# A change to a kernel

A Trainium2 kernel in Tile for eight cores. Each change is traced through the code before it is run; then its result is given, and at the end why.

## The inputs

From the reference program:

~~~python
kernel_name = 'mk_adj_preln_d1_adj_r2_3937d6'
_drawn_inputs = setup_float32
def setup_float32(seed: int=0):
    np.random.seed(seed)
    _w = jnp.asarray
    def _rec_inputs():
        import jax
        import jax.numpy as jnp
        _gk = jax.random.key(0)
        x = 7.22e-05 + 1 * jax.random.normal(jax.random.fold_in(_gk, 1), (8, 2048, 128), jnp.float32)
        _a = jax.random.bernoulli(jax.random.fold_in(_gk, 2), 0.000976562, (2048, 2048))
        _a = jnp.logical_or(_a, jnp.swapaxes(_a, -1, -2))
        _a = jnp.logical_or(_a, jnp.eye(2048, dtype=bool))
        _af = _a.astype(jnp.float32)
        _af = _af * jax.random.uniform(jax.random.fold_in(_gk, 3), (2048, 2048), jnp.float32, 0.05, 0.119748)
        adj = _af
        return (x, adj)
    x, adj = _rec_inputs()
    def _L0_gnn_setup():
        import jax, jax.numpy as jnp
        import numpy as np
        B, N, F_IN, F_OUT = (8, 2048, 128, 128)
        key = jax.random.key(0)
        k1, k2, k3 = jax.random.split(key, 3)
        H = jax.random.normal(k1, (B, N, F_IN), dtype=jnp.float32)
        W = jax.random.normal(k2, (F_IN, F_OUT), dtype=jnp.float32) * (1.0 / np.sqrt(F_IN))
        A = jax.random.normal(k3, (N, N), dtype=jnp.float32) * (1.414 * np.sqrt(2.0 / (N + N)))
        return {'H': H, 'W': W, 'A': A}
    _L0_gnn_all = _L0_gnn_setup()
    _L0_gnn_in = {k: v for k, v in _L0_gnn_all.items() if k in ('W',)}
    del _L0_gnn_all
    return {'x': x, 'adj': adj, 'L0_gnn_W': _L0_gnn_in['W']}
def setup_float32(seed=0):
    import zlib
    import numpy as np
    out = dict(_drawn_inputs(seed))
    spreads = {}
    factors = {}
    for name, (base, spread) in spreads.items():
        noise = np.random.default_rng([zlib.crc32(name.encode()), seed]).standard_normal(out[name].shape)
        drawn = base * np.exp(spread * noise) if base else spread * noise
        out[name] = jnp.asarray(drawn.astype(out[name].dtype))
    for name, factor in factors.items():
        out[name] = (out[name] * factor).astype(out[name].dtype)
    return out
def setup_inputs():
    return {k: jnp.asarray(v).astype(jnp.bfloat16) for k, v in setup_float32(0).items()}
~~~

## The kernel

This version passes the check below.

~~~python
from concourse import bass, mybir
from concourse.libnrt import ArmIdentity, get_dma_mask_from_physical
from concourse.masks import make_identity
F32 = mybir.dt.float32
BF = mybir.dt.bfloat16
ALU = mybir.AluOpType
ACT = mybir.ActivationFunctionType
AX = mybir.AxisListType
ET = mybir.EngineType
B, N, F = 8, 2048, 128
NR = 8
NB = N // NR
T = 16
EPS = 1e-5
N_ARMS = 512
WARM1 = 20
WARM2 = 12
TINY = 2e-35
def input_shard_spec():
    return {"x": (None, ("core_a", "core_b", "hbm"), None)}
def _chip_of(arm):
    base = arm.logical - arm.logical % 8
    chip = {}
    for k in range(N_ARMS):
        a = ArmIdentity(k, n=N_ARMS)
        if base <= a.logical < base + 8 and a.node_id_4 == arm.node_id_4:
            chip[a.logical - base] = a.pa
    assert len(chip) == 8 and all(p.rid == arm.pa.rid for p in chip.values())
    return chip
def _plan():
    plan = {}
    for k in range(N_ARMS):
        arm = ArmIdentity(k, n=N_ARMS)
        chip = _chip_of(arm)
        masks = {r: get_dma_mask_from_physical(chip[r].phys, chip[0].phys) for r in range(1, NR)}
        plan[arm.logical, arm.node_id_4] = (arm.logical % 8, chip[0], masks)
    return plan
PLAN = _plan()
def kernel(tc, ins, outs):
    nc = tc.nc
    x, adj, W = ins["x"], ins["adj"], ins["L0_gnn_W"]
    out = outs[0]
    from contextlib import ExitStack
    with ExitStack() as st:
        pool = st.enter_context(tc.sbuf_pool(name="sb", bufs=1))
        psa = st.enter_context(tc.psum_pool(name="psa", bufs=6))
        psb = st.enter_context(tc.psum_pool(name="psb", bufs=2))
        tmpp = st.enter_context(tc.sbuf_pool(name="tmpp", bufs=3))
        def bank():
            return psa.tile([128, 512], F32, name="bank")
        def side():
            return psb.tile([128, 512], F32, name="side")
        H = [pool.tile([128, T, F], BF, name=f"H{b}") for b in range(B)]
        G = [pool.tile([128, NR, 2 * F], BF, name=f"G{b}") for b in range(B - 1)]
        O = [pool.tile([128, 2 * F], BF, name=f"O{b}") for b in range(B - 1)]
        G7 = [pool.tile([64, NR, 2 * F], BF, name=f"G7{h}") for h in range(2)]
        O7 = [pool.tile([128, F], BF, name=f"O7{h}") for h in range(2)]
        PA = pool.tile([128, NR, T], F32, name="PA")
        tcc = st.enter_context(
            tc.collective(
                replica_groups=[list(range(8))],
                shared_outs=[h[:] for h in H] + [g[:] for g in G + G7] + [PA[:]],
                sems=20,
            )
        )
        sem_d, sem_lh, sem_lo = tcc.sems[17:20]
        xs = pool.tile([128, B, 2, F], BF, name="xs")
        xf = xs[:].rearrange("p b j f -> p b (j f)")
        xv = x[:, :, :].rearrange("b (p j) f -> p b (j f)", j=2)
        for k in range(2):
            nc.scalar.dma_start(out=xf[:, 2 * k : 2 * k + 2, :], in_=xv[:, 2 * k : 2 * k + 2, :])
        w = pool.tile([F, F], BF, name="w")
        nc.scalar.dma_start(out=w[:], in_=W[:, :])
        p_sp = nc.sync.partition_id()
        p_dve = nc.vector.partition_id()
        acol = pool.tile([128, T, NB], BF, name="acol")
        arow = [pool.tile([128, N], BF, name=f"arow{i}") for i in range(2)]
        acol_src = adj[:, bass.ds(p_sp * NB, NB)].rearrange("(p t) n -> p t n", t=T)
        for i in range(2):
            nc.sync.dma_start(out=arow[i][:], in_=adj[bass.ds(p_sp * NB + 128 * i, 128), :])
        CUTS = tuple(range(0, T + 2, 2))
        for lo, hi in zip(CUTS, CUTS[1:]):
            nc.sync.dma_start(out=acol[:, lo:hi, :], in_=acol_src[:, lo:hi, :])
        nc.sync.dma_start(out=xf[:, 4:8, :], in_=xv[:, 4:8, :])
        st.enter_context(tc.manual_schedule(engines={ET.DVE, ET.PE, ET.Activation, ET.Pool}))
        ident = pool.tile([128, 128], BF, name="ident")
        make_identity(nc, ident[:])
        perm = pool.tile([128, 2, 2, 128], BF, name="perm")
        nc.gpsimd.memset(perm[:], 0.0)
        for j in range(2):
            nc.gpsimd.tensor_copy(
                out=perm[:, :, j, 64 * j : 64 * j + 64], in_=ident[:].rearrange("p (k h) -> p h k", h=2)
            )
        junk = pool.tile([128, 256], BF, name="junk")
        nc.vector.memset(junk[:], 0.0)
        def warm(n, ps):
            for _ in range(n):
                nc.tensor.matmul(ps[:, 0:NB], junk[:, 0:128], junk[:], start=True, stop=True)
        epst = pool.tile([128, 1], F32, name="epst")
        nc.vector.memset(epst[:], EPS)
        tiny = pool.tile([128, 1], F32, name="tiny")
        nc.vector.memset(tiny[:], TINY)
        dummy = pool.tile([128, 1], F32, name="dummy")
        nc.scalar.activation(out=dummy[:], in_=epst[:], func=ACT.Sqrt)
        sel = pool.tile([128, NB], BF, name="sel")
        for j in range(2):
            nc.vector.tensor_copy(
                out=sel[:, 128 * j : 128 * j + 128].rearrange("k (q e) -> k q e", e=8),
                in_=ident[:, bass.ds(p_dve * 16, 16)].unsqueeze(2).to_broadcast([128, 16, 8]),
            )
        neg = pool.tile([128, 8], F32, name="neg")
        nc.vector.tensor_reduce(
            out=neg[:], in_=ident[:].rearrange("p (q e) -> p e q", e=8), axis=AX.X, op=ALU.add, negate=True
        )
        neg7 = pool.tile([128, 4, 2], F32, name="neg7")
        nc.vector.tensor_reduce(
            out=neg7[:], in_=ident[:].rearrange("p (j q e) -> p e j q", j=2, e=4), axis=AX.X, op=ALU.add, negate=True
        )
        x7 = pool.tile([128, 2, F], BF, name="x7")
        hw7 = pool.tile([128, 2, F], BF, name="hw7")
        warm(WARM1, side())
        stt = pool.tile([128, 2 * B, 6], F32, name="stats")
        small = {n: pool.tile([128, 2 * B], F32, name=n) for n in ("mean", "df", "v4", "rs")}
        c = pool.tile([128, B, 2, F], BF, name="c")
        cT = pool.tile([128, B, NB], BF, name="cT")
        hw = pool.tile([128, B, 2, F], BF, name="hw")
        def stats(b, j):
            nc.vector.bn_stats(out=stt[:, 2 * b + j, :], in_=xs[:, b, j, :])
        def moments(b, stage):
            mean, df, v4, _ = [small[n][:, 2 * b : 2 * b + 4] for n in ("mean", "df", "v4", "rs")]
            q = stt[:, 2 * b : 2 * b + 4, :]
            if stage == 0:
                nc.vector.tensor_tensor(out=df, in0=q[:, :, 1], in1=q[:, :, 4], op=ALU.subtract)
                nc.vector.tensor_tensor(out=v4, in0=q[:, :, 2], in1=q[:, :, 5], op=ALU.add)
                nc.vector.tensor_tensor(out=mean, in0=q[:, :, 1], in1=q[:, :, 4], op=ALU.add)
            elif stage == 1:
                nc.vector.tensor_tensor(out=df, in0=df, in1=df, op=ALU.mult)
                nc.vector.tensor_scalar(out=mean, in0=mean, scalar1=-0.5, scalar2=None, op0=ALU.mult)
            elif stage == 3:
                nc.vector.tensor_tensor(out=mean, in0=q[:, :, 1], in1=q[:, :, 4], op=ALU.add)
                nc.vector.tensor_scalar(out=mean, in0=mean, scalar1=-0.5, scalar2=None, op0=ALU.mult)
            else:
                nc.vector.scalar_tensor_tensor(out=v4, in0=v4, scalar=4.0 / F, in1=df, op0=ALU.mult, op1=ALU.add)
        def variance(b):
            df, v4 = [small[n][:, 2 * b : 2 * b + 4] for n in ("df", "v4")]
            q = stt[:, 2 * b : 2 * b + 4, :]
            nc.gpsimd.tensor_tensor(out=df, in0=q[:, :, 1], in1=q[:, :, 4], op=ALU.subtract)
            nc.gpsimd.tensor_tensor(out=v4, in0=q[:, :, 2], in1=q[:, :, 5], op=ALU.add)
            nc.gpsimd.tensor_tensor(out=df, in0=df, in1=df, op=ALU.mult)
            nc.gpsimd.tensor_scalar(out=v4, in0=v4, scalar1=4.0 / F, scalar2=None, op0=ALU.mult)
            nc.gpsimd.tensor_tensor(out=v4, in0=v4, in1=df, op=ALU.add)
        def deviation(b):
            v4 = small["v4"][:, 2 * b : 2 * b + 4]
            nc.scalar.activation(out=v4, in_=v4, func=ACT.Sqrt, bias=epst[:], scale=0.25)
        def inverse(b):
            nc.vector.reciprocal(out=small["rs"][:, 2 * b : 2 * b + 4], in_=small["v4"][:, 2 * b : 2 * b + 4])
        def normalize(b, j, eng):
            k = 2 * b + j
            eng.tensor_scalar(
                out=c[:, b, j, :], in0=xs[:, b, j, :], scalar1=small["mean"][:, k : k + 1],
                scalar2=small["rs"][:, k : k + 1], op0=ALU.add, op1=ALU.mult,
            )
        def center(b, j):
            k = 2 * b + j
            nc.vector.tensor_scalar(
                out=c[:, b, j, :], in0=xs[:, b, j, :], scalar1=small["mean"][:, k : k + 1], scalar2=0.0,
                op0=ALU.add, op1=ALU.max,
            )
        def recenter(b, j, eng):
            k = 2 * b + j
            eng.tensor_scalar(
                out=c[:, b, j, :], in0=xs[:, b, j, :], scalar1=small["mean"][:, k : k + 1], scalar2=1.0, op0=ALU.add,
                op1=ALU.mult,
            )
        def flip(b0):
            ps = side()
            for k in range(4):
                nc.tensor.matmul(
                    ps[:, 128 * k : 128 * k + 128], c[:, b0 + k // 2, k % 2, :], ident[:], start=True, stop=True
                )
            return ps
        def rectify(b, ps, k):
            nc.scalar.activation(
                out=cT[:, b, :], in_=ps[:, NB * k : NB * k + NB], func=ACT.Relu,
            )
        def own(b, j):
            return cT[:, b, 128 * j : 128 * j + 128]
        def times_w(b, ps, k):
            for j in range(2):
                o = NB * k + 128 * j
                nc.tensor.matmul(ps[:, o : o + 128], own(b, j), w[:], start=True, stop=True)
        def scale_hw(b0, ps):
            for k in range(4):
                b, j = b0 + k // 2, k % 2
                rs = small["rs"][:, 2 * b + j : 2 * b + j + 1]
                src = ps[k // 2][:, 128 * j : 128 * j + 128]
                if k < 2:
                    nc.scalar.activation(out=hw[:, b, j, :], in_=src, func=ACT.Copy, scale=rs)
                else:
                    nc.vector.tensor_scalar(out=hw[:, b, j, :], in0=src, scalar1=rs, scalar2=None, op0=ALU.mult)
        def keep_hw(b, ps, k):
            nc.scalar.copy(out=hw[:, b, :, :], in_=ps[:, NB * k : NB * k + NB].rearrange("p (j f) -> p j f", j=2))
        def send_h(b):
            inc = tcc.remote_dma_broadcast_einops(
                H[b][:], hw[:, b, :, :], remote_sem=tcc.sems[b], local_sem=sem_lh,
                repeat="R (q e) j f -> S (R q) (e j) f", sizes={"e": 8, "j": 2},
            )
            tcc.wait_inc(tcc.sems[b], inc, acquire=[H[b][:]])
        S = pool.tile([128, T, NB], BF, name="S")
        P = pool.tile([128, T], F32, name="P")
        PAIRS = [(0, 2), (2, 4), (4, 6), (6, 8), (8, 10), (10, 12), (12, 13), (13, 14), (14, 15), (15, 16)]
        banks = {}
        def rows(i, g):
            lo, hi = PAIRS[g]
            if i == 0:
                banks[g] = side() if g in (6, 7) else bank()
            art = arow[i][:].rearrange("p (m t) -> p m t", t=T)
            for t in range(lo, hi):
                o = NB * (t - lo) + 128 * i
                nc.tensor.matmul(
                    banks[g][:, o : o + 128], art[:, :, t], ident[:], start=(i == 0 and t == lo), stop=False
                )
        def cols(g, act):
            lo, hi = PAIRS[g]
            ps = banks[g]
            nc.tensor.matmul(ps[:, 0 : NB * (hi - lo)], ident[:], acol[:, lo:hi, :], start=False, stop=True)
            for t in range(lo, hi):
                src = ps[:, NB * (t - lo) : NB * (t - lo) + NB].rearrange("k (i j) -> k j i", j=2)
                dst = S[:, t, :].rearrange("k (j i) -> k j i", j=2)
                if act:
                    nc.scalar.activation(out=dst, in_=src, func=ACT.Relu, accum_out=P[:, t : t + 1])
                else:
                    nc.vector.tensor_scalar(
                        out=dst, in0=src, scalar1=0.0, scalar2=0.0, op0=ALU.max, op1=ALU.add,
                        accum_out=P[:, t : t + 1],
                    )
        for b, j in ((0, 0), (0, 1), (1, 0), (1, 1)):
            stats(b, j)
        moments(0, 0)
        stats(2, 0)
        moments(0, 1)
        moments(0, 2)
        deviation(0)
        for b in (0, 1):
            for j in range(2):
                center(b, j)
        inverse(0)
        stats(2, 1)
        stats(3, 0)
        stats(3, 1)
        f0 = flip(0)
        rectify(0, f0, 0)
        rectify(1, f0, 1)
        for g in range(4):
            rows(0, g)
        g01 = [side(), side()]
        for b in range(2):
            times_w(b, g01[b], 0)
        for k in range(3):
            moments(2, k)
        scale_hw(0, g01)
        deviation(2)
        for g in range(4, 6):
            rows(0, g)
        for g in range(3):
            rows(1, g)
        cols(0, False)
        inverse(2)
        for b in (2, 3):
            for j in range(2):
                normalize(b, j, nc.gpsimd)
        send_h(0)
        rows(1, 3)
        cols(1, True)
        for g in range(4, 6):
            rows(1, g)
        cols(2, False)
        for i in range(2):
            rows(i, 6)
        cols(3, True)
        for i in range(2):
            rows(i, 7)
        cols(4, False)
        cols(5, True)
        for i in range(2):
            rows(i, 8)
        cols(6, False)
        cols(7, False)
        for i in range(2):
            rows(i, 9)
        cols(8, True)
        cols(9, False)
        f2 = flip(2)
        rectify(2, f2, 0)
        rectify(3, f2, 1)
        g2 = side()
        spare = bank()
        warm(3, spare)
        times_w(2, g2, 0)
        times_w(3, g2, 1)
        warm(1, spare)
        keep_hw(2, g2, 0)
        keep_hw(3, g2, 1)
        pinc = tcc.remote_dma_broadcast_einops(
            PA[:], P[:], remote_sem=sem_d, local_sem=sem_lh, repeat="R p t -> S p R t",
        )
        tcc.wait_inc(sem_d, pinc, acquire=[PA[:]])
        send_h(1)
        for b, j in ((4, 0), (4, 1), (5, 0), (5, 1)):
            stats(b, j)
        moments(4, 3)
        for j in range(2):
            recenter(4, j, nc.gpsimd)
        send_h(2)
        send_h(3)
        warm(WARM2 - 2, spare)
        dsum = pool.tile([128, T], F32, name="dsum")
        dl = pool.tile([128, T], F32, name="dl")
        PIECES = ((0, 4), (4, T))
        for lo, hi in PIECES:
            nc.vector.tensor_reduce(
                out=dsum[:, lo:hi], in_=PA[:, :, lo:hi].rearrange("p r t -> p t r"), axis=AX.X, op=ALU.add
            )
        for lo, hi in PIECES:
            nc.scalar.activation(out=dsum[:, lo:hi], in_=dsum[:, lo:hi], func=ACT.Sqrt, bias=tiny[:])
        recenter(5, 0, nc.vector)
        recenter(5, 1, nc.vector)
        nc.vector.reciprocal(out=dl[:, 0:4], in_=dsum[:, 0:4])
        y = {}
        def product(b, j, t):
            if t == 0 and j == 0:
                y[b] = bank()
            nc.tensor.matmul(
                y[b][:, F * j : F * j + F], L[t][:, 128 * j : 128 * j + 128], H[b][:, t, :],
                start=(t == 0 and j == 0), stop=(t == T - 1 and j == 1),
            )
        nd = pool.tile([128, 2], F32, name="nd")
        nd7 = pool.tile([128, 2], F32, name="nd7")
        dd = pool.tile([128, 2, T], BF, name="dd")
        def split_degrees():
            nc.vector.tensor_copy(out=dd[:, 0, :], in_=dl[:])
            nc.vector.tensor_tensor(out=dd[:, 1, :], in0=dl[:], in1=dd[:, 0, :], op=ALU.subtract)
        def own_degrees():
            ps = bank()
            rhs = dd[:].rearrange("k a t -> k (a t)")
            nc.tensor.matmul(
                ps[:, 0 : 2 * T], sel[:, 0:128], rhs, start=True, stop=True
            )
            for h in range(2):
                o = 2 * T * (h + 1)
                nc.tensor.matmul(
                    ps[:, o : o + 2 * T], sel[:, h:NB:2], rhs, start=True, stop=True
                )
            pick = pool.tile([128, 2, 2, 8], F32, name="pick")
            for a in range(2):
                nc.vector.tensor_tensor(
                    out=pick[:, :, a, :], in0=ps[:, T * a : T * a + T].rearrange("p (e j) -> p j e", j=2),
                    in1=neg[:].unsqueeze(1).to_broadcast([128, 2, 8]), op=ALU.mult,
                )
            nc.vector.tensor_reduce(out=nd[:], in_=pick[:].rearrange("p j a e -> p j (a e)"), axis=AX.X, op=ALU.add)
            return ps
        def last_degrees(ps):
            pick7 = pool.tile([128, 2, 2, 4, 2], F32, name="pick7")
            for h in range(2):
                o = 2 * T * (h + 1)
                nc.vector.tensor_tensor(
                    out=pick7[:, h],
                    in0=ps[:, o : o + 2 * T].rearrange("p (a e g j) -> p g a e j", a=2, g=2, j=2)[:, h],
                    in1=neg7[:].unsqueeze(1).to_broadcast([128, 2, 4, 2]), op=ALU.mult,
                )
            nc.vector.tensor_reduce(out=nd7[:], in_=pick7[:].rearrange("p h a e j -> p h (a e j)"), axis=AX.X, op=ALU.add)
        def last_hw():
            ps = side()
            for h in range(2):
                for j in range(2):
                    nc.tensor.matmul(
                        ps[:, F * h : F * h + F], perm[:, h, j, :], hw[:, B - 1, j, :], start=(j == 0), stop=(j == 1)
                    )
            return ps
        outv = out[:, :, :].rearrange("b (r p j) f -> b p r (j f)", r=NR, j=2)
        tmps = {}
        def post(b, j):
            if b not in tmps:
                tmps[b] = tmpp.tile([128, 2, F], F32, name="tmp")
            nc.vector.scalar_tensor_tensor(
                out=tmps[b][:, j, :], in0=y[b][:, F * j : F * j + F], scalar=nd[:, j : j + 1], in1=hw[:, b, j, :],
                op0=ALU.mult, op1=ALU.add,
            )
        def close(b, js):
            lo, hi = js
            nc.vector.scalar_tensor_tensor(
                out=O[b][:, F * lo : F * hi], in0=tmps[b][:, lo:hi, :].rearrange("p j f -> p (j f)"), scalar=0.0,
                in1=xf[:, b, F * lo : F * hi], op0=ALU.max, op1=ALU.add,
            )
        def keep(b):
            nc.scalar.dma_start(out=outv[b, :, 0, :], in_=O[b][:])
        def gather(b):
            sem = tcc.sems[B + b]
            for arm in tc.SwitchCoreId([ET.Pool, ET.SP], n=N_ARMS):
                rank, root, masks = PLAN[arm.logical, arm.node_id_4]
                if rank == 0:
                    tcc.wait_inc(sem, sum(m.bit_count() for m in masks.values()), acquire=[G[b][:]])
                    nc.sync.dma_start(out=outv[b, :, 1:, :], in_=G[b][:, 1:, :])
                else:
                    tcc.remote_dma(
                        G[b][:, rank, :], O[b][:], remote_sem=sem, local_sem=sem_lo,
                        pid=root.pnc, routing_id=root.rid, dma_engine_mask=masks[rank],
                    )
        out7 = out[B - 1].rearrange("(r k h j) f -> r h j k f", r=NR, h=2, j=2)
        outg = out[B - 1].rearrange("(r k h j) f -> h k r (j f)", r=NR, h=2, j=2)
        def half(h):
            yh = bank()
            for t in range(T):
                nc.tensor.matmul(
                    yh[:, 0:F], L[t][:, h:NB:2],
                    H[B - 1][:, t, :], start=(t == 0), stop=(t == T - 1),
                )
            return yh
        def finish_half(h, yh):
            tmp = tmpp.tile([128, F], F32, name="tmp7")
            nc.vector.scalar_tensor_tensor(
                out=tmp[:], in0=yh[:, 0:F], scalar=nd7[:, h : h + 1], in1=hw7[:, h, :], op0=ALU.mult, op1=ALU.add,
            )
            nc.vector.scalar_tensor_tensor(
                out=O7[h][:], in0=tmp[:], scalar=0.0, in1=x7[:, h, :], op0=ALU.max, op1=ALU.add,
            )
        def keep_half(h):
            for j in range(2):
                nc.gpsimd.dma_start(out=out7[0, h, j], in_=O7[h][64 * j : 64 * j + 64, :])
        def gather_half(h):
            sem = tcc.sems[2 * B - 1 + h]
            for arm in tc.SwitchCoreId([ET.Pool, ET.SP], n=N_ARMS):
                rank, root, masks = PLAN[arm.logical, arm.node_id_4]
                if rank == 0:
                    tcc.wait_inc(sem, 2 * sum(m.bit_count() for m in masks.values()), acquire=[G7[h][:]])
                    nc.sync.dma_start(out=outg[h, :, 1:, :], in_=G7[h][:, 1:, :])
                else:
                    for j in range(2):
                        tcc.remote_dma(
                            G7[h][:, rank, F * j : F * j + F], O7[h][64 * j : 64 * j + 64, :], remote_sem=sem,
                            local_sem=sem_lo, pid=root.pnc, routing_id=root.rid, dma_engine_mask=masks[rank],
                        )
                    if h == 1:
                        tcc.wait_inc(
                            sem_lo, (B + 3) * masks[rank].bit_count(),
                            acquire_for_writing=[o[:] for o in O + O7], block_collective=True,
                        )
        def finish(b):
            post(b, 0)
            post(b, 1)
            close(b, (0, 2))
        def batch(b):
            for t in range(T):
                for j in range(2):
                    product(b, j, t)
        L = [pool.tile([128, NB], BF, name=f"L{t}") for t in range(T)]
        def scaled_row(t):
            args = dict(in0=S[:, t, :], scalar1=dl[:, t : t + 1], scalar2=None, op0=ALU.mult)
            if t in (3, 6, 9, 13):
                nc.scalar.activation(out=L[t][:], in_=S[:, t, :], func=ACT.Copy, scale=dl[:, t : t + 1])
            elif t in (8, 12):
                nc.gpsimd.tensor_scalar(out=L[t][:], **args)
            else:
                nc.vector.tensor_scalar(out=L[t][:], **args)
        def scaled_hw(b, ps, k):
            for j in range(2):
                nc.scalar.activation(
                    out=hw[:, b, j, :], in_=ps[:, NB * k + F * j : NB * k + F * j + F], func=ACT.Copy,
                    scale=small["rs"][:, 2 * b + j : 2 * b + j + 1],
                )
        variance(4)
        for t in range(T):
            scaled_row(t)
            if t == 0:
                nc.vector.reciprocal(out=dl[:, 4:T], in_=dsum[:, 4:T])
            if t == 12:
                g4 = side()
                for b in (4, 5):
                    times_w(b, g4, b - 4)
            for j in range(2):
                product(0, j, t)
            if t == 0:
                f4 = flip(4)
            if t == 9:
                for b in (4, 5):
                    rectify(b, f4, b - 4)
        deviation(4)
        split_degrees()
        inverse(4)
        for b in (4, 5):
            scaled_hw(b, g4, b - 4)
            send_h(b)
        for b, j in ((6, 0), (6, 1), (7, 0), (7, 1)):
            stats(b, j)
        moments(6, 3)
        for j in range(2):
            recenter(6, j, nc.vector)
            recenter(7, j, nc.gpsimd)
        variance(6)
        deviation(6)
        for t in range(T):
            if t == 2:
                ps_deg = own_degrees()
            if t == 12:
                f6 = flip(6)
                for b in (6, 7):
                    rectify(b, f6, b - 6)
            for j in range(2):
                product(1, j, t)
        post(0, 0)
        post(0, 1)
        close(0, (0, 2))
        inverse(6)
        gather(0)
        last_degrees(ps_deg)
        for t in range(T):
            if t == 1:
                g6 = side()
                for b in (6, 7):
                    times_w(b, g6, b - 6)
                for b in (6, 7):
                    scaled_hw(b, g6, b - 6)
                    send_h(b)
            if t == 12:
                g7 = last_hw()
                nc.scalar.copy(out=hw7[:], in_=g7[:, 0 : 2 * F].rearrange("p (h f) -> p h f", h=2))
            for j in range(2):
                product(2, j, t)
        finish(1)
        keep(0)
        keep(1)
        gather(1)
        for j in range(2):
            nc.scalar.dma_start(
                out=x7[64 * j : 64 * j + 64], in_=x[B - 1].rearrange("(k h j) f -> j k h f", h=2, j=2)[j]
            )
        batch(3)
        finish(2)
        keep(2)
        gather(2)
        for b in range(4, B - 1):
            batch(b)
            finish(b - 1)
            keep(b - 1)
            gather(b - 1)
        y7 = half(0)
        finish(B - 2)
        keep(B - 2)
        gather(B - 2)
        finish_half(0, y7)
        gather_half(0)
        keep_half(0)
        y7 = half(1)
        finish_half(1, y7)
        tcc.wait_inc(
            sem_lh, 9 * nc.gpsimd.remote_dma_broadcast_local_sem_inc,
            acquire_for_writing=[hw[:], P[:]], block_collective=True,
        )
        gather_half(1)
        keep_half(1)
~~~

## The check

Each version is built for the chip and then run in the instruction-level simulator with its race detector on. The run must end, and the outputs must be finite and agree with the reference within bounds. A version can fail by a data race, a semaphore race, a deadlock, NaN or inf, wrong values, a read of memory that it has not written, or a refusal by the build. The simulator fills memory that was never written with NaN and refuses most reads of bytes that still belong to an earlier tile. Tile gives a tile its slot at its first write; tiles of one tag take their slots in the order in which the code first writes them, while other ready work may be reordered; a deadlock over slots is found when the kernel is built. The race detector takes semaphore waits and drains, with what follows from them, as order. Queue order serves between TensorE's matmuls and transposes, except in the row-tile case below; on another engine it does not order a compute instruction's write after an earlier compute instruction's read, whatever the distance. It also counts as data races, when nothing orders them, two engines on one PSUM bank and 32-partition quadrant, reads included; two matmuls from different row tiles of one tiling mode into one bank and quadrant; and two Pool instructions in which different Q7 cores both read or both write the same 16 partitions, the cores being counted from each operand's start partition. A wait on an engine's compute instruction covers its earlier compute instructions. Most reads of SBUF or PSUM bytes last written under another tensor's name are refused, padding included.

## Change 1, to the kernel above

~~~diff
--- before.py
+++ after.py
@@ -300,7 +300,6 @@
         times_w(3, g2, 1)
         warm(1, spare)
         keep_hw(2, g2, 0)
-        keep_hw(3, g2, 1)
         pinc = tcc.remote_dma_broadcast_einops(
             PA[:], P[:], remote_sem=sem_d, local_sem=sem_lh, repeat="R p t -> S p R t",
         )
@@ -312,8 +311,7 @@
         for j in range(2):
             recenter(4, j, nc.gpsimd)
         send_h(2)
-        send_h(3)
-        warm(WARM2 - 2, spare)
+        warm(WARM2 - 3, spare)
         dsum = pool.tile([128, T], F32, name="dsum")
         dl = pool.tile([128, T], F32, name="dl")
         PIECES = ((0, 4), (4, T))
@@ -323,9 +321,11 @@
             )
         for lo, hi in PIECES:
             nc.scalar.activation(out=dsum[:, lo:hi], in_=dsum[:, lo:hi], func=ACT.Sqrt, bias=tiny[:])
+        keep_hw(3, g2, 1)
+        send_h(3)
         recenter(5, 0, nc.vector)
+        nc.vector.reciprocal(out=dl[:, 0:4], in_=dsum[:, 0:4])
         recenter(5, 1, nc.vector)
-        nc.vector.reciprocal(out=dl[:, 0:4], in_=dsum[:, 0:4])
         y = {}
         def product(b, j, t):
             if t == 0 and j == 0:
@@ -337,9 +337,6 @@
         nd = pool.tile([128, 2], F32, name="nd")
         nd7 = pool.tile([128, 2], F32, name="nd7")
         dd = pool.tile([128, 2, T], BF, name="dd")
-        def split_degrees():
-            nc.vector.tensor_copy(out=dd[:, 0, :], in_=dl[:])
-            nc.vector.tensor_tensor(out=dd[:, 1, :], in0=dl[:], in1=dd[:, 0, :], op=ALU.subtract)
         def own_degrees():
             ps = bank()
             rhs = dd[:].rearrange("k a t -> k (a t)")
@@ -456,27 +453,32 @@
         L = [pool.tile([128, NB], BF, name=f"L{t}") for t in range(T)]
         def scaled_row(t):
             args = dict(in0=S[:, t, :], scalar1=dl[:, t : t + 1], scalar2=None, op0=ALU.mult)
-            if t in (3, 6, 9, 13):
+            if t in (3, 6, 9):
                 nc.scalar.activation(out=L[t][:], in_=S[:, t, :], func=ACT.Copy, scale=dl[:, t : t + 1])
-            elif t in (8, 12):
+            elif t == 8:
                 nc.gpsimd.tensor_scalar(out=L[t][:], **args)
             else:
                 nc.vector.tensor_scalar(out=L[t][:], **args)
-        def scaled_hw(b, ps, k):
-            for j in range(2):
-                nc.scalar.activation(
-                    out=hw[:, b, j, :], in_=ps[:, NB * k + F * j : NB * k + F * j + F], func=ACT.Copy,
-                    scale=small["rs"][:, 2 * b + j : 2 * b + j + 1],
-                )
+        def hw_part(b, j, ps, k, act):
+            rs = small["rs"][:, 2 * b + j : 2 * b + j + 1]
+            src = ps[:, F * k : F * k + F]
+            if act:
+                nc.scalar.activation(out=hw[:, b, j, :], in_=src, func=ACT.Copy, scale=rs)
+            else:
+                nc.vector.tensor_scalar(out=hw[:, b, j, :], in0=src, scalar1=rs, scalar2=None, op0=ALU.mult)
         variance(4)
         for t in range(T):
             scaled_row(t)
             if t == 0:
                 nc.vector.reciprocal(out=dl[:, 4:T], in_=dsum[:, 4:T])
-            if t == 12:
+            if t == 6:
+                deviation(4)
+            if t == 11:
                 g4 = side()
                 for b in (4, 5):
                     times_w(b, g4, b - 4)
+                for k in (0, 2, 3):
+                    hw_part(4 + k // 2, k % 2, g4, k, True)
             for j in range(2):
                 product(0, j, t)
             if t == 0:
@@ -484,24 +486,27 @@
             if t == 9:
                 for b in (4, 5):
                     rectify(b, f4, b - 4)
-        deviation(4)
-        split_degrees()
-        inverse(4)
-        for b in (4, 5):
-            scaled_hw(b, g4, b - 4)
-            send_h(b)
+            if t == 11:
+                inverse(4)
+        hw_part(4, 1, g4, 1, False)
+        send_h(4)
         for b, j in ((6, 0), (6, 1), (7, 0), (7, 1)):
             stats(b, j)
+        variance(6)
+        send_h(5)
+        nc.vector.tensor_copy(out=dd[:, 0, :], in_=dl[:])
         moments(6, 3)
+        nc.vector.tensor_tensor(out=dd[:, 1, :], in0=dl[:], in1=dd[:, 0, :], op=ALU.subtract)
         for j in range(2):
             recenter(6, j, nc.vector)
-            recenter(7, j, nc.gpsimd)
-        variance(6)
+            nc.scalar.activation(
+                out=c[:, 7, j, :], in_=xs[:, 7, j, :], func=ACT.Relu, bias=small["mean"][:, 14 + j : 15 + j]
+            )
         deviation(6)
         for t in range(T):
-            if t == 2:
+            if t == 8:
                 ps_deg = own_degrees()
-            if t == 12:
+            if t == 11:
                 f6 = flip(6)
                 for b in (6, 7):
                     rectify(b, f6, b - 6)
@@ -518,22 +523,23 @@
                 g6 = side()
                 for b in (6, 7):
                     times_w(b, g6, b - 6)
-                for b in (6, 7):
-                    scaled_hw(b, g6, b - 6)
-                    send_h(b)
+                for k in range(4):
+                    hw_part(6 + k // 2, k % 2, g6, k, True)
+                send_h(6)
+                send_h(7)
             if t == 12:
                 g7 = last_hw()
                 nc.scalar.copy(out=hw7[:], in_=g7[:, 0 : 2 * F].rearrange("p (h f) -> p h f", h=2))
             for j in range(2):
                 product(2, j, t)
+        for j in range(2):
+            nc.scalar.dma_start(
+                out=x7[64 * j : 64 * j + 64], in_=x[B - 1].rearrange("(k h j) f -> j k h f", h=2, j=2)[j]
+            )
         finish(1)
         keep(0)
         keep(1)
         gather(1)
-        for j in range(2):
-            nc.scalar.dma_start(
-                out=x7[64 * j : 64 * j + 64], in_=x[B - 1].rearrange("(k h j) f -> j k h f", h=2, j=2)[j]
-            )
         batch(3)
         finish(2)
         keep(2)
~~~

### Trace

1. The hunks in order.
- `keep_hw(3, g2, 1)` leaves its place before the `P` broadcast, and `send_h(3)` leaves the place after `send_h(2)`. The warm count falls from `WARM2 - 2` to `WARM2 - 3`.
- Both moved calls reappear after the two `dsum` Sqrt activations. `reciprocal(dl[:, 0:4])` now sits between the two halves of `recenter(5, ...)`.
- `split_degrees` is removed; its two DVE instructions are inlined later, writing `dd`.
- `scaled_row` moves t = 13 and t = 12 to VectorE. `scaled_hw` becomes `hw_part`, which reads `small["rs"]` and a side bank and writes `hw`.
- In the first product loop, `deviation(4)` moves to t = 6, `g4` moves to t = 11 with three `hw_part` calls, and `inverse(4)` goes to the end of trip 11.
- After that loop come `hw_part(4, 1, ...)`, `send_h(4)`, stats, `variance(6)`, `send_h(5)` and the `dd` writes. `c[:, 7]` comes from ScalarE. `own_degrees` moves to t = 8 and `flip(6)` to t = 11.
- In batch 2 the `g6` parts are all on ScalarE, followed by two sends. The `x7` loads move ahead of `finish(1)`.

2. `keep_hw(3, g2, 1)` now follows the Sqrt of `dsum`, which needs the reduction of `PA`. Could this close a cycle across cores? `PA` needs every core's `P` broadcast. That broadcast is issued on Pool before `send_h(1)`, and it reads `P`, written by `cols`. None of these needs `hw[:, 3]`. The Pool order is then P, `send_h(1)`, recenters of batch 4, `send_h(2)`, `send_h(3)`. `send_h(3)` waits for ScalarE, which waits for `PA`, which is already sent. No cycle forms.

3. Does the later read of `g2` clash over side slots? The side tag has two slots. `f2` and `g2` occupy them, and the next side tile is `f4`, written by `flip(4)` at the end of trip 0. `f4` takes the slot of `f2`, whose readers are the two `rectify` calls issued earlier. `g4` takes the slot of `g2`, whose last reader is `keep_hw(3)`, far earlier on ScalarE than trip 11. The slots close.

4. `recenter(5, 1, nc.vector)` after the reciprocal needs only `mean` columns 10 and 11, written by `moments(4, 3)`. `flip(4)` reads `c[:, 5]` later. This is harmless. The reciprocal reads `dsum[:, 0:4]` after the Sqrt, still in order.

5. `scaled_row` hand trips: t = 0 uses `dl` column 0 from the first reciprocal; `reciprocal(dl[:, 4:T])` follows in trip 0. t = 3 is ScalarE on column 3, t = 6 is ScalarE on column 6, and t = 8 is Pool. t = 12, 13 and 15 are VectorE on written columns. Each `L[t]` is written in its own trip before `product(0, j, t)`. This closes.

6. `deviation(4)` at t = 6 turns `v4` columns 8 to 11 into a standard deviation. `variance(4)` on Pool is emitted before the loop, so the operand is written. `inverse(4)` reads that result into `rs` columns 8 to 11.

7. Does every `hw_part` of trip 11 find its scale written? The trip runs in this code order:
- `scaled_row(11)`, on VectorE.
- `g4 = side()`, then `times_w(4, g4, 0)` and `times_w(5, g4, 1)`; `cT[:, 4]` and `cT[:, 5]` come from `rectify` at the end of trip 9.
- `for k in (0, 2, 3): hw_part(4 + k // 2, k % 2, g4, k, True)`.
- two `product(0, j, 11)` calls.
- at the bottom, `if t == 11: inverse(4)`.

For k = 0, b = 4 and j = 0, so `rs = small["rs"][:, 8:9]`. For k = 2, b = 5 and j = 0, column 10. For k = 3, column 11. Each is the `scale=rs` operand of a ScalarE activation.

8. Who wrote those columns earlier? `rs` is written only by `inverse`: `inverse(0)` covers 0:4, `inverse(2)` covers 4:8, `inverse(4)` covers 8:12 and `inverse(6)` covers 12:16. No memset touches `small`, and `moments` and `variance` never write `rs`. At the three activations only columns 0 to 7 hold data.

Could dependency tracking turn the order round? Dependencies follow the order in which the code issues accesses. The activations come first, so `inverse(4)` is a write after a read and waits for them; a read never waits for a later write. The manual schedule covers DVE and Activation and gives no reason for a swap. So columns 8, 10 and 11 are read before any write, on every schedule. This is not a race, because that same write-after-read edge orders the pair.

9. What follows: pool `sb` has one buffer and `rs` is its own tag, so no earlier tile's value lies there. The bytes are never-written memory. The activations would take them as scale for `hw[:, 4, 0, :]` and both halves of `hw[:, 5]`, which `send_h(4)` and `send_h(5)` broadcast to every core's `H`. The remaining part, `hw_part(4, 1, g4, 1, False)`, is emitted after `inverse(4)` and reads a written column 9.

10. Remaining places. VectorE and ScalarE both read bank `g4`; the Trainium skill says that even two reads of one bank and quadrant collide, but here `hw_part(4, 1)` comes after `inverse(4)` in VectorE's queue. `inverse(4)` waits for ScalarE's last read of `rs`, which is made by those same `g4` activations, so the pair is ordered.

11. `variance(6)` reads `stt` columns 12 to 15 after four `stats`, and `moments(6, 3)` writes `mean` 12 to 15 before the recenters. The new ScalarE Relu writes `max(x + mean, 0)` with a negated mean, and the later `rectify` applies Relu again, so the value matches. Its bias is a `[128, 1]` SBUF operand, which is legal.

12. `dd` is written whole, both halves, before `own_degrees` at t = 8 of batch 1. The bank-tag order is unchanged: `y[1]` at t = 0, then `ps_deg`. `post(0, ...)` reads `nd` after that loop. In batch 2, `inverse(6)` precedes `g6` at t = 1, so the four `hw_part` calls there read written columns; this is the order that trip 11 lacks.

13. Broadcast counts: eight `send_h` and one `P` remain, which matches the factor 9 in the last `sem_lh` wait. Each semaphore `tcc.sems[b]` still gets one broadcast. `x7` is loaded before `finish_half` reads it, and nothing else uses it.

14. Forecast: the certain fault is the read of `rs` columns 8, 10 and 11 in trip 11, ahead of `inverse(4)` in the same trip. It occurs on every schedule, and everything else checked closes. The first event is a read of never-written bytes.

Verdict before the run: it reads memory that it has not written, or goes out of bounds (chance of passing: 3 in 100).

### Result

The version read memory that it had not written, or went out of bounds.

~~~text
concourse.bass_interp.WorkerFailure: Worker process crashed during simulation: 1 (exit code 1), 2 (exit code 1), 3 (exit code 1), 4 (exit code 1), 5 (exit code 1), 6 (exit code 1), 7 (exit code 1), 8 (exit code 1)
Worker 1 raised RuntimeError: Attempt to read data for sbuf tensor rs_212 (id: 53) accessed memory that's uninitialized
(The other workers' errors are in this exception's `raised`, and on stderr.)
~~~

## Trying a fix

Steps 7 to 9 found it: `rs_212` is `small["rs"]`, whose columns 8, 10 and 11 trip 11's three `hw_part` activations take as scale. A repair must emit `inverse(4)` after `deviation(4)` and before them; the end of trip 10 does so and keeps the interleaving.

~~~diff
--- before.py
+++ after.py
@@ -487,5 +487,5 @@
                 for b in (4, 5):
                     rectify(b, f4, b - 4)
-            if t == 11:
+            if t == 10:
                 inverse(4)
         hw_part(4, 1, g4, 1, False)
~~~

Columns 8 to 11 of `rs` are now written before all four `hw_part` readers, and `deviation(4)` of trip 6 precedes the reciprocal. The step 10 order between ScalarE and VectorE on bank `g4` no longer comes through `inverse(4)`; it rests on Tile serializing two engines on one bank. Semaphore counts and tile allocations stay the same. A hidden fault in the rest of the rearranged code is the remaining risk. Chance of passing: 87 in 100.

The patched version passed the check.

The run confirms that moving `inverse(4)` cures the unwritten read; the patched version was not run on a chip. The patch gives up only the reciprocal's later place in VectorE's queue: it now stands ahead of `scaled_row(11)`. Another place is inside trip 11, between `scaled_row(11)` and the three `hw_part` calls. The pass covers the whole version, so no other hunk was proven alone.

## Why change 1 failed

Dependencies follow the order in which the code issues accesses, so a write issued after a read waits for that read and never feeds it. The rule comes from Tile's tracking of accesses. Before the change, `inverse(4)` stood after the first product loop and ahead of every `scaled_hw` call.

A chip would be harmed as well: it would scale `hw[:, 4, 0, :]` and both halves of `hw[:, 5]` by whatever bytes lay there, and `send_h` would carry them to every core (not run).

The trace in hindsight. The forecast was right, by the right cause. Steps 7 and 8 decided it, listing trip 11 in code order and the four writers of `rs`. Recounted, both hold.

One detail is false, without effect: step 4 gives `recenter(5, 1, nc.vector)` `mean` columns 10 and 11, but with k = 11 it reads column 11 alone.

Step 10's ordering of the `g4` reads through `inverse(4)` holds only for the failing version; with the reciprocal in trip 10 that write-after-read edge is gone. In the patched version the ScalarE and VectorE reads of one bank rest on Tile's same-bank serialization, and the check passed. For the checker, the pass also settles the points of steps 2, 3, 11, 12 and 13: the late `send_h(3)`, side slots, Relu bias, `dd` and send counts.

To carry over. When a step is pulled forward or its operand's writer is moved back, list the calls in code order and check that the writer of every operand the step reads, here each per-partition scale column, is issued before that read, not merely in the same trip of a loop.
